# A change to a kernel

A Trainium2 kernel in raw Bass. Each change is traced through the code before it is run; then its result is given, and at the end why.

## The inputs

The reference program's inputs, by name, type and shape:

~~~text
x: float32 [64, 32, 512]
ctx_1024: float32 [64, 257, 512]
mask_Bx1x1xS2_fk0: float32 [64, 1, 1, 257]
L0_xattn_Wq: float32 [512, 512]
L0_xattn_bq: float32 [512]
L0_xattn_Wk: float32 [512, 512]
L0_xattn_bk: float32 [512]
L0_xattn_Wv: float32 [512, 512]
L0_xattn_bv: float32 [512]
L0_xattn_Wo: float32 [512, 512]
L0_xattn_bo: float32 [512]
L0_attn_in_proj_w: float32 [512, 2048]
L0_attn_conv_w: float32 [1024, 1, 4]
L0_attn_conv_b: float32 [1024]
L0_attn_x_proj_w: float32 [1024, 33]
L0_attn_dt_w: float32 [1024]
L0_attn_dt_b: float32 [1024]
L0_attn_A_log: float32 [1024, 16]
L0_attn_D: float32 [1024]
L0_attn_out_proj_w: float32 [1024, 512]
L0_ffn_w1: float32 [2048, 512]
L0_ffn_b1: float32 [2048]
L0_ffn_w2: float32 [512, 2048]
L0_ffn_b2: float32 [512]
~~~

## The kernel

This version passes the check below. Parts that the changes do not touch are left out, as marked.

~~~python
from contextlib import ExitStack
import concourse.bass as bass
from concourse import mybir
P = 128
ALU = mybir.AluOpType
ACT = mybir.ActivationFunctionType
AX = mybir.AxisListType
F32 = mybir.dt.float32
BF16 = mybir.dt.bfloat16
RMAX = bass.bass_isa.ReduceOp.max
B, S, D = 64, 32, 512
KEYS = 257
H, DEPTH = 16, 32
DI, NS, TAPS = 1024, 16, 4
FF = 2048
DC, IC, FC = D // P, DI // P, FF // P
BT = P // S
NT = B // BT
HC = P // DEPTH
KF = 2 * P
TB = 512
QSCALE = float(DEPTH) ** -0.5
NEG = -1.0e9
LN_EPS, Q_EPS = 1e-5, 1e-8
ROUND = 1.5 * 2.0 ** 23
LOWEST = -3.0e38
def wait(engine, semaphore, value):
    if isinstance(value, int) and value <= 0:
        return
    engine.wait_ge(semaphore, value)
def perceiver_kernel(nc, x, ctx_kv, mask, Wq, bq, Wk, bk, Wv, bv, Wo, bo, Win, conv_w, conv_b, Wx,
# ... lines 32 to 35 left out
    vlast_dram = nc.dram_tensor("vlast_dram", [B, D], F32, kind="Internal").ap()
    bcd_dram = nc.dram_tensor("bcd_dram", [2 * NS + 1, P], F32, kind="Internal").ap()
    x2_dram = nc.dram_tensor("x2_dram", [NT * P, D], F32, kind="Internal").ap()
    xn3_dram = nc.dram_tensor("xn3_dram", [P, DC, NT * P], F32, kind="Internal").ap()
    sw2_dram = nc.dram_tensor("sw2_dram", [1, D], F32, kind="Internal").ap()
    with ExitStack() as ctx:
        def sem(name):
            return ctx.enter_context(nc.semaphore(name))
        bank = [ctx.enter_context(nc.psum_tensor(f"bank{i}", [P, 512], F32)) for i in range(8)]
        def keep(name, shape, dt=F32):
            return ctx.enter_context(nc.sbuf_tensor(name, shape, dt))
# ... lines 47 to 50 left out
        def sb(name, shape, dt=F32):
            return first.enter_context(nc.sbuf_tensor(name, shape, dt))
        wq_sb = sb("wq_sb", [P, DC, D])
        wk_sb = sb("wk_sb", [P, DC, D])
        wv_sb = sb("wv_sb", [P, DC, D])
        wo_sb = sb("wo_sb", [P, DC, D])
        win_sb = sb("win_sb", [P, DC, 2 * DI])
# ... lines 58 to 65 left out
        ctx_sb = sb("ctx_sb", [P, 2, D])
        ctxT = sb("ctxT", [P, DC, KF])
        klastT = sb("klastT", [P, DC, B])
        KT = sb("KT", [P, DC, KEYS + 1])
        V = sb("V", [P, 2, 2, D])
# ... lines 71 to 74 left out
        PT = sb("PT", [P, 2, DC, P])
        PTl = sb("PTl", [1, DC, P])
        Qd = sb("Qd", [P, DC, BT, P])
        oT = sb("oT", [P, DC, P])
        soft = sb("soft", [P, 4, DC])
# ... lines 80 to 90 left out
        BC = sb("BC", [P, 2 * NS + 1, P])
        dA = sb("dA", [P, 2, NS * BT, S])
        hb = sb("hb", [P, NS, P])
        xpad = hb[:].rearrange("p n q -> p (n q)")[:, 0:IC * BT * (S + TAPS - 1)].rearrange(
            "p (e s) -> p e s", s=S + TAPS - 1)
        x2 = sb("x2", [P, D])
# ... lines 97 to 100 left out
        def sc(name, shape, dt=F32):
            return second.enter_context(nc.sbuf_tensor(name, shape, dt))
# ... lines 103 to 138 left out
        ctxT_psum = sem("ctxT_psum")
        ctxT_copied = sem("ctxT_copied")
        k_psum = sem("k_psum")
        k_copied = sem("k_copied")
        kcol_copied = sem("kcol_copied")
        v_psum = sem("v_psum")
        v_copied = sem("v_copied")
        qk_psum = sem("qk_psum")
        scored = sem("scored")
# ... lines 148 to 207 left out
        h_maxed = sem("h_maxed")
        hr_step = sem("hr_step")
        hq_ready = sem("hq_ready")
        y_psum = sem("y_psum")
        row_step = sem("row_step")
        row_prep = sem("row_prep")
        xb_ready = sem("xb_ready")
        f_scaled = sem("f_scaled")
        wT_copied_v = sem("wT_copied_v")
        fmax_step = sem("fmax_step")
        o_ready = sem("o_ready")
        x2_loaded = [sem("x2_loaded0"), sem("x2_loaded1")]
        out_stored = [sem("out_stored0"), sem("out_stored1")]
        block = ctx.enter_context(nc.Block())
        SCANS = [{"c": range(0, 4), "d": range(4, 7)},
                 {"a": range(7, 9), "b": range(9, 10), "c": range(10, 13), "d": range(13, 15)},
                 {"a": range(15, 17), "b": range(17, 18), "c": range(18, 21), "d": range(21, 23)},
                 {"a": range(23, 24), "b": range(24, 25), "c": range(25, 27), "d": range(27, 29),
                  "e": range(29, 30), "f": range(30, 32)}]
        DECAYS = {(0, "p"): (0,), (0, "q"): (1,), (0, "d"): (2,), (1, "b"): (3,), (1, "d"): (4,),
                  (2, "b"): (5,), (2, "d"): (6,), (3, "c"): (7,)}
        def schedule(part, engine):
            part.load_context(0)
            part.kv_transpose(0, 0)
            part.load_context(1)
            part.kv_keys(0, 0)
            part.kv_values(0, 0)
            part.ln_q(0)
            part.q_product(0)
            part.q_spread(0)
            def interval(ta, tm, tail, more):
                for b in range(BT):
                    following = ta is not None and (b < BT - 1 or more)
                    g = ta * BT + b if ta is not None else None
                    start = b == 0 and tm is not None
                    def place(name):
                        if tm is not None:
                            part.decays(tm, DECAYS.get((b, name), ()))
                            part.scans(tm, SCANS[b].get(name, ()))
                    if start:
                        part.mamba_pad(tm)
                        if tail:
                            part.mamba_gated(tm - 1)
                    if b == 0 and ta is not None:
                        part.residual(ta)
                    if ta is not None:
                        part.scores(g, ta, b)
                    if start:
                        if tail:
                            part.mamba_out(tm - 1, ta)
                        part.mamba_conv(tm)
                    elif following:
                        part.kv_transpose(g + 1, 0)
                        if not isinstance(g, int) or g + 2 < B:
                            part.load_context(g + 2)
                    place("a")
                    if ta is not None:
                        part.softmax(g)
                    if start:
                        part.mamba_gates(tm)
                        if tail:
                            part.out_sum(tm - 1)
                        part.mamba_bcd(tm, ta)
                        if following:
                            part.kv_transpose(g + 1, ta - 1)
                            if not isinstance(g, int) or g + 2 < B:
                                part.load_context(g + 2)
                        if tail:
                            part.out_norm(tm - 1)
                        part.mamba_keep(tm)
                        part.mamba_dt(tm)
                    place("b")
                    place("p")
                    if following:
                        part.kv_keys(g + 1, ta if b == 0 else 0)
                    place("q")
                    if ta is not None:
                        part.transpose_p(g, following, ta if b == 0 else 0)
                        if following:
                            part.kv_values(g + 1, (b + 1) % 2)
                    if start and tail:
                        part.out_transpose(tm - 1, tm)
                    place("c")
                    if ta is not None:
                        part.weigh_values(g, ta, b)
                        if b == 0 and more:
                            part.ln_q(ta + 1)
                        if b == BT - 1:
                            part.wo_product(ta)
                            if more:
                                part.q_product(ta + 1)
                    place("d")
                    if ta is not None and b == BT - 1:
                        part.x1_write(ta)
                        if more:
                            part.q_spread(ta + 1)
                        place("e")
                        part.mamba_norm(ta)
                        part.mamba_transpose(ta)
                        part.mamba_in(ta)
                    elif b == BT - 1:
                        place("e")
                    place("f")
            interval(0, None, False, True)
            interval(1, 0, False, True)
            with engine.Fori(2, NT - 1) as t:
                interval(t, t - 1, True, True)
            interval(NT - 1, NT - 2, True, False)
            interval(None, NT - 1, True, False)
            part.mamba_gated(NT - 1)
            part.mamba_out(NT - 1, None)
            part.out_sum(NT - 1)
            part.out_norm(NT - 1)
            part.out_transpose(NT - 1, NT - 1)
        class Part:
            def load_context(self, g): pass
            def kv_transpose(self, g, summed): pass
            def kv_keys(self, g, t): pass
            def kv_values(self, g, r): pass
            def ln_q(self, t): pass
            def q_product(self, t): pass
            def q_spread(self, t): pass
            def residual(self, t): pass
            def scores(self, g, t, b): pass
            def softmax(self, g): pass
            def transpose_p(self, g, following, t): pass
            def weigh_values(self, g, t, b): pass
            def wo_product(self, t): pass
            def x1_write(self, t): pass
            def mamba_norm(self, t): pass
            def mamba_transpose(self, t): pass
            def mamba_in(self, t): pass
            def mamba_pad(self, t): pass
            def mamba_conv(self, t): pass
            def mamba_gates(self, t): pass
            def mamba_bcd(self, t, ta): pass
            def mamba_keep(self, t): pass
            def mamba_dt(self, t): pass
            def decays(self, t, chunks): pass
            def scans(self, t, steps): pass
            def mamba_gated(self, t): pass
            def mamba_out(self, t, ta): pass
            def out_sum(self, t): pass
            def out_norm(self, t): pass
            def out_transpose(self, t, now): pass
        def tile_rows(t):
            return bass.ds(t * P, P)
        def wT_in(n):
            return bank[n % 4][:, 0:256].bitcast(BF16).rearrange("p (k q) -> p k q", k=4)
        def wT_out(n):
            if n < FC:
                return w1qT[:, :, n * P:(n + 1) * P]
            j, q = (n - FC) // 4, (n - FC) % 4
            return w2qT[:, 4 * q:4 * (q + 1), j * P:(j + 1) * P]
        def apart(engine):
            engine.sem_inc(passed, 1)
        KV_DMAS, OTHER_DMAS = 7, 12
        @block.sync
        def _(sp):
            with nc.allow_non_contiguous_dma(reason="small vectors, once"):
                sp.dma_start(idf[:], ident_f).then_inc(kv_loaded, 16)
                sp.dma_start(idb[:], ident_b).then_inc(kv_loaded, 16)
                sp.dma_start(ln_out[0:B, 0, :], ctx_kv[:, KEYS - 1, :]).then_inc(last_rows, 16)
                sp.dma_start(wv_sb[:], Wv.rearrange("(c p) n -> p c n", p=P)).then_inc(kv_loaded, 16)
                sp.dma_start(wk_sb[:], Wk.rearrange("(c p) n -> p c n", p=P)).then_inc(kv_loaded, 16)
                for i, v in enumerate((bq, bk, bv)):
                    sp.dma_start(bqkv[:, i, :], v.rearrange("(c p) -> p c", p=P)).then_inc(kv_loaded, 16)
            class Loads(Part):
                def load_context(self, g):
                    wait(sp, ctxT_psum, 2 * g)
                    sp.dma_start(ctx_sb[:], ctx_kv[g, 0:KF, :].rearrange("(h p) d -> p h d", p=P)
                                 ).then_inc(ctx_loaded, 16)
                    wait(sp, mask_scaled, g)
                    sp.dma_start(maskb[:], mask_rows[g].partition_broadcast(P)).then_inc(mask_loaded, 16)
                def transpose_p(self, g, following, t):
                    wait(sp, o_psum, g)
                    sp.dma_start(vlast[:], vlast_dram[bass.ds(g, 1), :]).then_inc(vlast_loaded, 16)
                def ln_q(self, t):
                    wait(sp, xbo_ready, t)
                    wait(sp, ln_done[0], t)
                    sp.dma_start(x_sb[:], x_rows[tile_rows(t), :]).then_inc(x_loaded, 16)
                    if isinstance(t, int) and t == 0:
                        rest_of_setup()
                def mamba_bcd(self, t, ta):
                    wait(sp, bc_loaded, 16 * t)
                    sp.wait_ge(bcd_copied, t + 1)
                    sp.dma_start(bcd_dram, bcd[:]).then_inc(bcd_stored, 16)
                    sp.wait_ge(bcd_stored, 16 * (t + 1))
                    apart(sp)
                    wait(sp, scan_step, 4 * IC * t)
                    sp.dma_start(BC[:], bcd_dram.partition_broadcast(P)).then_inc(bc_loaded, 16)
                def out_sum(self, t):
                    sp.wait_ge(x2_ready, t + 1)
                    apart(sp)
                    sp.dma_start(x2_dram[tile_rows(t), :], x2[:]).then_inc(x2_stored, 16)
                def out_transpose(self, t, now):
                    sp.wait_ge(xn3T_copied, t + 1)
                    apart(sp)
                    sp.dma_start(xn3_dram[:, :, tile_rows(t)], xn3T[:]).then_inc(xn3_stored, 16)
# ... lines 407 to 448 left out
        def _(pe):
# ... lines 450 to 455 left out
            for c in range(DC):
                pe.matmul(bank[1][0:B, :], hb[:, c, 0:B], wv_sb[:, c, :], start=(c == 0), stop=(c == DC - 1))
            for m in range(DC):
                for c in range(DC):
                    last = pe.matmul(bank[2][:, m * B:(m + 1) * B], wk_sb[:, c, m * P:(m + 1) * P], hb[:, c, 0:B],
                                     start=(c == 0), stop=(c == DC - 1))
            last.then_inc(last_psum, 1)
            pe.wait_ge(setup, 2)
            class Products(Part):
                def kv_transpose(self, g, summed):
                    wait(pe, v_copied, 2 * g)
                    pe.wait_ge(ctx_loaded, 16 * (g + 1))
                    for h in range(2):
                        if h == 1:
                            wait(pe, x2_ready, summed)
                        for c in range(DC):
                            last = pe.transpose(bank[h][:, c * P:(c + 1) * P], ctx_sb[:, h, c * P:(c + 1) * P], idf[:])
                        last.then_inc(ctxT_psum, 1)
                def kv_keys(self, g, t):
                    pe.wait_ge(ctxT_copied, 2 * (g + 1))
                    wait(pe, x1_ready, t)
                    for j in range(2):
                        for m in (2 * j, 2 * j + 1):
                            for c in range(DC):
                                last = pe.matmul(bank[2 + j][:, (m % 2) * KF:(m % 2 + 1) * KF],
                                                 wk_sb[:, c, m * P:(m + 1) * P], ctxT[:, c, :],
                                                 start=(c == 0), stop=(c == DC - 1))
                        last.then_inc(k_psum, 1)
                def kv_values(self, g, r):
                    for h in range(2):
                        for c in range(DC):
                            last = pe.matmul(bank[h][:], ctxT[:, c, h * P:(h + 1) * P], wv_sb[:, c, :],
                                             start=(c == 0), stop=(c == DC - 1))
                        last.then_inc(v_psum, 1)
                def scores(self, g, t, b):
                    if b == 0:
                        pe.wait_ge(qd_ready, HC * (t + 1))
                    pe.wait_ge(k_copied, DC * (g + 1))
                    pe.wait_ge(kcol_copied, g + 1)
                    for m in range(DC):
                        if m == 1:
                            wait(pe, o_copied, HC * g)
                        if m >= 2:
                            pe.wait_ge(scored, DC * g + m - 1)
                        pe.matmul(bank[4 + m % 2][:, 0:KEYS], Qd[:, m, b, :], KT[:, m, 0:KEYS],
                                  start=True, stop=True).then_inc(qk_psum, 1)
                def transpose_p(self, g, following, t):
                    pe.wait_ge(p_ready, DC * (g + 1))
                    if following:
                        pe.wait_ge(k_copied, DC * (g + 2))
                    wait(pe, bcd_copied, t)
                    for h in range(2):
                        for m in range(DC):
                            last = pe.transpose(bank[2 + h][:, m * P:(m + 1) * P], Pr[:, m, h * P:(h + 1) * P], idf[:])
                        last.then_inc(pt_psum, 1)
                    for m in range(DC):
                        last = pe.transpose(bank[4][0:1, m * P:(m + 1) * P], Pr[:, m, KF:KEYS], idf[:])
                    last.then_inc(pt_psum, 1)
                def weigh_values(self, g, t, b):
                    r = b % 2
                    pe.wait_ge(v_copied, 2 * (g + 1))
                    pe.wait_ge(pt_copied, 2 * (g + 1))
                    pe.wait_ge(pt1_copied, g + 1)
                    pe.wait_ge(vlast_loaded, 16 * (g + 1))
                    for m in range(DC):
                        o = bank[5][:, m * P:(m + 1) * P]
                        for h in range(2):
                            pe.matmul(o, V[:, r, h, m * P:(m + 1) * P], PT[:, h, m, :], start=(h == 0), stop=False)
                        last = pe.matmul(o, vlast[0:1, m * P:(m + 1) * P], PTl[0:1, m, :], start=False, stop=True)
                    last.then_inc(o_psum, 1)
                def wo_product(self, t):
                    pe.wait_ge(o_copied, HC * BT * (t + 1))
                    for m in range(DC):
                        last = pe.matmul(bank[2][:], oT[:, m, :], wo_sb[:, m, :], start=(m == 0), stop=(m == DC - 1))
                    last.then_inc(wo_psum, 1)
                def q_product(self, t):
                    pe.wait_ge(ln_done[0], t + 1)
                    if isinstance(t, int) and t == 0:
                        pe.wait_ge(k_copied, DC)
                        pe.wait_ge(wq_scaled, 2)
                    for c in range(DC):
                        last = pe.transpose(bank[3][:, c * P:(c + 1) * P], ln_out[:, 0, c * P:(c + 1) * P], idf[:])
                    last.then_inc(xnT_psum, 1)
                    pe.wait_ge(xnT_copied, t + 1)
                    for m in range(DC):
                        for c in range(DC):
                            last = pe.matmul(bank[4][:, m * P:(m + 1) * P], wq_sb[:, c, m * P:(m + 1) * P],
                                             xnT[:, c, :], start=(c == 0), stop=(c == DC - 1))
                    last.then_inc(q_psum, 1)
                def mamba_transpose(self, t):
                    pe.wait_ge(ln_done[1], t + 1)
                    wait(pe, zs_ready, 2 * t)
                    if not (isinstance(t, int) and t < 2):
                        pe.wait_ge(xn3T_copied, t - 1)
                    for c in range(DC):
                        last = pe.transpose(bank[6][:, c * P:(c + 1) * P], ln_out[:, 1, c * P:(c + 1) * P], idf[:])
                    last.then_inc(xn2T_psum, 1)
                def in_product(self, q):
                    for e in range(4):
                        for c in range(DC):
                            n = (4 * q + e) * P
                            last = pe.matmul(bank[7 - q % 2][:, e * P:(e + 1) * P], win_sb[:, c, n:n + P],
                                             xn2T[:, c, :], start=(c == 0), stop=(c == DC - 1))
                    last.then_inc(in_psum, 1)
                def mamba_in(self, t):
                    pe.wait_ge(xn2T_copied, t + 1)
                    self.in_product(0)
                    self.in_product(1)
                def mamba_gates(self, t):
                    for q in (2, 3):
                        pe.wait_ge(xpad_ready, 2 * t + q - 1)
                        self.in_product(q)
                def mamba_bcd(self, t, ta):
                    pe.wait_ge(xs_ready, t + 1)
                    if ta is not None:
                        pe.wait_ge(scored, DC * (ta * BT + 1))
                    for c in range(IC):
                        last = pe.matmul(bank[4][0:2 * NS + 1, 0:P], wx_sb[:, c, :], xs[:, c, :],
                                         start=(c == 0), stop=(c == IC - 1))
                    last.then_inc(bcd_psum, 1)
                def mamba_out(self, t, ta):
                    pe.wait_ge(y_ready, t + 1)
                    pe.wait_ge(v_copied, 2 * (ta * BT + 1) if ta is not None else 2 * B)
                    for c in range(IC):
                        last = pe.matmul(bank[1][:], zs[:, c, :], wout_sb[:, c, :], start=(c == 0), stop=(c == IC - 1))
                    last.then_inc(out_psum, 1)
                def out_transpose(self, t, now):
                    pe.wait_ge(ln_done[2], t + 1)
                    pe.wait_ge(zs_ready, 2 * now + 2)
                    for c in range(DC):
                        last = pe.transpose(bank[6][:, c * P:(c + 1) * P], ln_out[:, 2, c * P:(c + 1) * P], idf[:])
                    last.then_inc(xn3T_psum, 1)
            schedule(Products(), pe)
            pe.wait_ge(xn3T_copied, NT)
            for n in range(2 * FC):
                pe.wait_ge(w_quantised, 1 if n < FC else 2)
                if n >= 4:
                    pe.wait_ge(wT_copied_v if n % 2 else wT_copied, (n - 4) // 2 + 1)
                for k in range(4):
                    src = (w1q[:, n, k * P:(k + 1) * P] if n < FC
                           else w2q[:, (n - FC) // 4, (4 * ((n - FC) % 4) + k) * P:(4 * ((n - FC) % 4) + k + 1) * P])
                    last = pe.transpose(bank[n % 4][:, 64 * k:64 * (k + 1)].bitcast(BF16), src, idb[:])
                last.then_inc(wT_psum, 1)
# ... lines 599 to 613 left out
                    for k in range(FC):
                        last = pe.matmul(bank[r][:], hq[:, r, k, :], w2qT[:, k, :], start=(k == 0), stop=(k == FC - 1))
                    last.then_inc(y_psum, 1)
        @block.scalar
        def _(act):
            act.wait_ge(kv_loaded, 16 * KV_DMAS)
            act.wait_ge(setup_pool, 2)
            class Functions(Part):
                def kv_keys(self, g, t):
                    wait(act, qk_psum, DC * g)
                    for m in range(DC):
                        act.wait_ge(k_psum, 2 * g + m // 2 + 1)
                        act.activation(KT[:, m, 0:KF], bank[2 + m // 2][:, (m % 2) * KF:(m % 2 + 1) * KF],
                                       ACT.Identity, bias=bqkv[:, 1, m:m + 1]).then_inc(k_copied, 1)
                def kv_values(self, g, r):
                    wait(act, o_psum, g - 1)
                    for h in range(2):
                        act.wait_ge(v_psum, 2 * g + h + 1)
                        act.copy(V[:, r, h, :], bank[h][:]).then_inc(v_copied, 1)
                def ln_q(self, t):
                    if isinstance(t, int) and t == 0:
                        act.wait_ge(w_loaded, 16 * OTHER_DMAS)
                        act.activation(A_sb[:], A_sb[:], ACT.Exp).then_inc(setup_act, 1)
                def q_product(self, t):
                    act.wait_ge(xnT_psum, t + 1)
                    wait(act, q_psum, t)
                    act.copy(xnT[:].rearrange("p c q -> p (c q)"), bank[3][:]).then_inc(xnT_copied, 1)
                def softmax(self, g):
                    act.wait_ge(neg_ready, g + 1)
                    for m in range(DC):
                        act.activation(Pr[:, m, :], Pr[:, m, :], ACT.Exp, bias=soft[:, 1, m:m + 1],
                                       accum_out=soft[:, 2, m:m + 1]).then_inc(exp_done, 1)
                def transpose_p(self, g, following, t):
                    act.wait_ge(pt_psum, 3 * g + 2)
                    act.copy(PT[:, 1].rearrange("p m q -> p (m q)"), bank[3][:]).then_inc(pt1_copied, 1)
                def mamba_transpose(self, t):
                    act.wait_ge(xn2T_psum, t + 1)
                    wait(act, in_psum, 4 * t)
                    act.copy(xn2T[:].rearrange("p c q -> p (c q)"), bank[6][:]).then_inc(xn2T_copied, 1)
                def mamba_pad(self, t):
                    wait(act, scan_step, 4 * IC * t)
                    for q in range(2):
                        act.wait_ge(in_psum, 4 * t + q + 1)
                        act.copy(xpad[:, 16 * q:16 * (q + 1), TAPS - 1:],
                                 bank[7 - q][:].rearrange("p (e s) -> p e s", s=S)).then_inc(xpad_ready, 1)
                def mamba_gates(self, t):
                    act.wait_ge(conv_done, TAPS * IC * (t + 1))
                    act.activation(xs[:], xs[:], ACT.Silu).then_inc(xs_ready, 1)
                    wait(act, out_psum, t)
                    for q in range(2):
                        act.wait_ge(in_psum, 4 * t + q + 3)
                        act.activation(zs[:, 4 * q:4 * (q + 1), :].rearrange("p e q -> p (e q)"), bank[7 - q][:],
                                       ACT.Silu).then_inc(zs_ready, 1)
                def mamba_dt(self, t):
                    act.wait_ge(dt_step, 9 * t + 8)
                    act.activation(hb[:, 0:IC, :], dt[:], ACT.Abs).then_inc(dt_act, 1)
                    act.wait_ge(dt_act, 3 * t + 1)
                    act.activation(hb[:, 0:IC, :], hb[:, 0:IC, :], ACT.Exp, scale=-1.0).then_inc(dt_act, 1)
                    act.wait_ge(dt_act, 3 * t + 2)
                    act.activation(hb[:, 0:IC, :], hb[:, 0:IC, :], ACT.Ln, bias=1.0).then_inc(dt_act, 1)
                def decays(self, t, chunks):
                    if 0 in chunks:
                        act.wait_ge(dt_step, 9 * t + 9)
                    for c in chunks:
                        wait(act, scan_step, 4 * IC * t + (4 * (c - 2) + 2 if c >= 2 else 0))
                        for n in range(NS):
                            last = act.activation(
                                dA[:, c % 2, n * BT:(n + 1) * BT, 1:],
                                dt[:, c, :].rearrange("p (b s) -> p b s", s=S)[:, :, 1:],
                                ACT.Exp, scale=A_sb[:, c, n:n + 1])
                        last.then_inc(dA_ready, 1)
                def out_transpose(self, t, now):
                    act.wait_ge(xn3T_psum, t + 1)
                    if not (isinstance(t, int) and t == 0):
                        act.wait_ge(xn3_stored, 16 * t)
                    act.copy(xn3T[:].rearrange("p c q -> p (c q)"), bank[6][:]).then_inc(xn3T_copied, 1)
            schedule(Functions(), act)
            for n in range(0, 2 * FC, 2):
                act.wait_ge(wT_psum, n + 1)
                act.copy(wT_out(n), wT_in(n)).then_inc(wT_copied, 1)
            act.sem_inc(h_ready, 8)
            act.wait_ge(f_scaled, 1)
# ... lines 696 to 707 left out
        def _(pool):
# ... lines 709 to 711 left out
            def rstd(i, t):
                pool.wait_ge(ln_stat[i], 2 * (t + 1))
                apart(pool)
                pool.tensor_scalar(stats[:, i, 8:9], stats[:, i, 7:8], LN_EPS, None, ALU.add).then_inc(ln_rstd[i], 1)
                pool.wait_ge(ln_rstd[i], 2 * t + 1)
                pool.tensor_tensor(stats[:, i, 9:10], stats[:, i, 8:9], consts[:, 0:1], ALU.pow).then_inc(ln_rstd[i], 1)
            class Side(Part):
                def kv_keys(self, g, t):
                    wait(pool, qk_psum, DC * g)
                    wait(pool, scored, DC * g)
                    pool.wait_ge(setup, 2)
                    pool.tensor_copy(KT[:, :, KF:KEYS], klastT[:, :, bass.ds(g, 1)]).then_inc(kcol_copied, 1)
                    pool.wait_ge(mask_loaded, 16 * (g + 1))
                    apart(pool)
                    pool.tensor_scalar(maskn[:], maskb[:], NEG, 1.0, ALU.mult, ALU.mult).then_inc(mask_scaled, 1)
                def ln_q(self, t):
                    rstd(0, t)
                def residual(self, t):
                    if isinstance(t, int):
                        pool.wait_ge(w_loaded, 16 * OTHER_DMAS)
                    pool.wait_ge(x_loaded, 16 * (t + 1))
                    wait(pool, x1_ready, t)
                    pool.tensor_tensor(xbo[:], x_sb[:], bo_sb[:], ALU.add).then_inc(xbo_ready, 1)
                def mamba_norm(self, t):
                    rstd(1, t)
                def mamba_pad(self, t):
                    wait(pool, scan_step, 4 * IC * t)
                    pool.wait_ge(last_psum, 1)
                    apart(pool)
                    pool.memset(xpad[:, :, 0:TAPS - 1], 0.0).then_inc(xpad_zeroed, 1)
                def out_norm(self, t):
                    rstd(2, t)
                def mamba_keep(self, t):
                    wait(pool, x2_stored, 16 * t)
                    wait(pool, ln_done[2], t)
                    pool.wait_ge(x1_ready, t + 1)
                    apart(pool)
                    pool.tensor_copy(x2[:], x1[:]).then_inc(x1_kept, 1)
# ... lines 750 to 760 left out
        def _(dve):
# ... lines 762 to 769 left out
            dve.tensor_tensor(klastT[:], bank[2][:, 0:DC * B].rearrange("p (m b) -> p m b", b=B),
                              bqkv[:, 1, :].unsqueeze(2).broadcast_to([P, DC, B]), ALU.add).then_inc(setup, 1)
            def layernorm(i, t, rows, used, count):
                dve.bn_stats(stats[:, i, 0:6], rows).then_inc(ln_stat[i], 1)
                dve.wait_ge(ln_stat[i], 2 * t + 1)
                apart(dve)
                dve.bn_aggr(stats[:, i, 6:8], stats[:, i, 0:6]).then_inc(ln_stat[i], 1)
                dve.wait_ge(ln_stat[i], 2 * t + 2)
                dve.wait_ge(ln_rstd[i], 2 * (t + 1))
                wait(dve, used, count)
                dve.tensor_scalar(ln_out[:, i, :], rows, stats[:, i, 6:7], stats[:, i, 9:10],
                                  ALU.subtract, ALU.mult).then_inc(ln_done[i], 1)
            class Elementwise(Part):
                def kv_transpose(self, g, summed):
                    wait(dve, v_psum, 2 * g)
                    for h in range(2):
                        dve.wait_ge(ctxT_psum, 2 * g + h + 1)
                        dve.tensor_copy(ctxT[:, :, h * P:(h + 1) * P],
                                        bank[h][:].rearrange("p (c q) -> p c q", q=P)).then_inc(ctxT_copied, 1)
                def ln_q(self, t):
                    dve.wait_ge(x_loaded, 16 * (t + 1))
                    layernorm(0, t, x_sb[:], xnT_psum, t)
                    if isinstance(t, int) and t == 0:
                        dve.wait_ge(w_loaded, 16 * OTHER_DMAS)
                        dve.tensor_scalar(wq_sb[:], wq_sb[:], QSCALE, None, ALU.mult).then_inc(wq_scaled, 1)
                        dve.tensor_scalar(bqkv[:, 0, :], bqkv[:, 0, :], QSCALE, None, ALU.mult).then_inc(wq_scaled, 1)
                        dve.wait_ge(wq_scaled, 2)
                        dve.wait_ge(setup_act, 1)
                        dve.tensor_scalar(A_sb[:], A_sb[:], -1.0, None, ALU.mult).then_inc(setup_own, 1)
                        dve.wait_ge(setup_own, 2)
                def q_spread(self, t):
                    dve.wait_ge(q_psum, t + 1)
                    wait(dve, qk_psum, DC * BT * t)
                    for j in range(HC):
                        rows = slice(j * DEPTH, (j + 1) * DEPTH)
                        dve.tensor_tensor(
                            Qd[rows, :, :, j * S:(j + 1) * S],
                            bank[4][rows, :].rearrange("p (m b q) -> p m b q", m=DC, b=BT),
                            bqkv[rows, 0, :].unsqueeze(2).unsqueeze(3).broadcast_to([DEPTH, DC, BT, S]),
                            ALU.add).then_inc(qd_ready, 1)
                def scores(self, g, t, b):
                    wait(dve, pt_psum, 3 * g)
                    dve.wait_ge(mask_scaled, g + 1)
                    apart(dve)
                    for m in range(DC):
                        dve.wait_ge(qk_psum, DC * g + m + 1)
                        apart(dve)
                        dve.tensor_tensor_reduce(Pr[:, m, :], bank[4 + m % 2][:, 0:KEYS], maskn[:], 1.0, LOWEST,
                                                 ALU.add, ALU.max, soft[:, 0, m:m + 1]).then_inc(scored, 1)
                    dve.wait_ge(scored, DC * (g + 1))
                    dve.tensor_scalar(soft[:, 1, :], soft[:, 0, :], -1.0, None, ALU.mult).then_inc(neg_ready, 1)
                def softmax(self, g):
                    dve.wait_ge(exp_done, DC * (g + 1))
                    dve.reciprocal(soft[:, 3, :], soft[:, 2, :]).then_inc(recip_done, 1)
                    dve.wait_ge(recip_done, g + 1)
                    for m in range(DC):
                        dve.tensor_scalar(Pr[:, m, :], Pr[:, m, :], soft[:, 3, m:m + 1], None, ALU.mult).then_inc(p_ready, 1)
                def transpose_p(self, g, following, t):
                    dve.wait_ge(pt_psum, 3 * g + 1)
                    dve.tensor_copy(PT[:, 0].rearrange("p m q -> p (m q)"), bank[2][:]).then_inc(pt_copied, 1)
                    dve.wait_ge(pt_psum, 3 * g + 3)
                    dve.tensor_copy(PTl[:].rearrange("p m q -> p (m q)"), bank[4][0:1, :]).then_inc(pt_copied, 1)
                def weigh_values(self, g, t, b):
                    dve.wait_ge(o_psum, g + 1)
                    if b == 0:
                        wait(dve, wo_psum, t)
                    for j in range(HC):
                        rows = slice(j * DEPTH, (j + 1) * DEPTH)
                        dve.tensor_tensor(
                            oT[rows, :, b * S:(b + 1) * S],
                            bank[5][rows, :].rearrange("p (m q) -> p m q", m=DC)[:, :, j * S:(j + 1) * S],
                            bqkv[rows, 2, :].unsqueeze(2).broadcast_to([DEPTH, DC, S]), ALU.add).then_inc(o_copied, 1)
                def x1_write(self, t):
                    dve.wait_ge(wo_psum, t + 1)
                    dve.wait_ge(xbo_ready, t + 1)
                    wait(dve, x1_kept, t)
                    dve.tensor_tensor(x1[:], bank[2][:], xbo[:], ALU.add).then_inc(x1_ready, 1)
                def mamba_norm(self, t):
                    dve.wait_ge(x1_ready, t + 1)
                    if isinstance(t, int):
                        dve.wait_ge(vlast_stored, 16)
                    layernorm(1, t, x1[:], xn2T_psum, t)
                def mamba_conv(self, t):
                    dve.wait_ge(xpad_zeroed, t + 1)
                    for half in range(2):
                        for k in range(TAPS):
                            for c in range(4 * half, 4 * half + 4):
                                acc = xs[:, c, :].rearrange("p (b s) -> p b s", s=S)
                                src = xpad[:, c * BT:(c + 1) * BT, TAPS - 1 - k:TAPS - 1 - k + S]
                                tap = convw[:, c, TAPS - 1 - k:TAPS - k]
                                if k == 0:
                                    dve.wait_ge(xpad_ready, 2 * t + half + 1)
                                    dve.tensor_scalar(acc, src, tap, chan[:, 0, c:c + 1],
                                                      ALU.mult, ALU.add).then_inc(conv_done, 1)
                                else:
                                    dve.wait_ge(conv_done, TAPS * IC * t + TAPS * 4 * half + 4 * (k - 1) + c % 4 + 1)
                                    dve.scalar_tensor_tensor(acc, src, tap, acc, ALU.mult, ALU.add).then_inc(conv_done, 1)
                def mamba_bcd(self, t, ta):
                    dve.wait_ge(bcd_psum, t + 1)
                    wait(dve, bcd_stored, 16 * t)
                    dve.tensor_copy(bcd[:], bank[4][0:2 * NS + 1, 0:P]).then_inc(bcd_copied, 1)
                def mamba_dt(self, t):
                    dve.wait_ge(bc_loaded, 16 * (t + 1))
                    wait(dve, dA_ready, IC * t)
                    for c in range(IC):
                        dve.tensor_scalar(dt[:, c, :], BC[:, 2 * NS, :], chan[:, 1, c:c + 1], chan[:, 2, c:c + 1],
                                          ALU.mult, ALU.add).then_inc(dt_step, 1)
                    dve.wait_ge(dt_act, 3 * (t + 1))
                    dve.scalar_tensor_tensor(dt[:], dt[:], 0.0, hb[:, 0:IC, :], ALU.max, ALU.add).then_inc(dt_step, 1)
                    dve.wait_ge(dt_step, 9 * (t + 1))
                    dve.wait_ge(xs_ready, t + 1)
                    dve.tensor_tensor(u[:], dt[:], xs[:], ALU.mult).then_inc(u_ready, 1)
                def scans(self, t, steps):
                    flat = hb[:].rearrange("p n q -> p (n q)")
                    for k in steps:
                        c = k // 4
                        if k == 0:
                            dve.wait_ge(u_ready, t + 1)
                        else:
                            dve.wait_ge(scan_step, 4 * IC * t + k)
                        if k % 4 == 0:
# ... lines 891 to 896 left out
                        elif k % 4 == 2:
                            ins = dve.tensor_tensor(hb[:], hb[:], BC[:, NS:2 * NS, :], ALU.mult)
                        else:
                            ins = dve.tensor_reduce(u[:, c, :], hb[:].rearrange("p n q -> p q n"), AX.X, ALU.add)
                        ins.then_inc(scan_step, 1)
                def mamba_gated(self, t):
                    dve.wait_ge(scan_step, 4 * IC * (t + 1))
                    for c in range(IC):
                        dve.scalar_tensor_tensor(u[:, c, :], xs[:, c, :], chan[:, 3, c:c + 1], u[:, c, :],
                                                 ALU.mult, ALU.add).then_inc(y_step, 1)
                    dve.wait_ge(y_step, IC * (t + 1))
                    dve.wait_ge(zs_ready, 2 * (t + 1))
                    dve.tensor_tensor(zs[:], u[:], zs[:], ALU.mult).then_inc(y_ready, 1)
                def out_sum(self, t):
                    dve.wait_ge(out_psum, t + 1)
                    dve.wait_ge(x1_kept, t + 1)
                    dve.tensor_tensor(x2[:], bank[1][:], x2[:], ALU.add).then_inc(x2_ready, 1)
                def out_norm(self, t):
                    dve.wait_ge(x2_ready, t + 1)
                    layernorm(2, t, x2[:], xn3T_psum, t)
                    dve.wait_ge(ln_done[2], t + 1)
                    dve.tensor_reduce(xmax[:, 1:2], ln_out[:, 2, :], AX.X, ALU.max).then_inc(max_step, 1)
                    dve.wait_ge(max_step, 2 * t + 1)
                    dve.tensor_tensor(xmax[:, 0:1], xmax[:, 0:1], xmax[:, 1:2], ALU.max).then_inc(max_step, 1)
# ... lines 921 to 923 left out
            def step(instruction):
                steps[0] += 1
                instruction.then_inc(fstep, 1)
                dve.wait_ge(fstep, steps[0])
# ... lines 928 to 950 left out
            step(dve.reciprocal(fg[:, 2:3], fg[:, 1:2]))
            step(dve.tensor_scalar(fs[:, 5, :], fs[:, 1, :], fg[:, 1:2], None, ALU.mult))
            step(dve.reciprocal(fs[:, 6, :], fs[:, 5, :]))
            step(dve.tensor_tensor(fs[:, 7, :], fs[:, 0, :], fs[:, 6, :], ALU.mult))
# ... lines 955 to 975 left out
            dve.wait_ge(sw2_loaded, 32)
            dve.tensor_scalar(srow, srow, fg[:, 5:6], None, ALU.mult).then_inc(row_prep, 1)
            dve.wait_ge(row_prep, 1)
            dve.reciprocal(orow[:, 0, :], srow).then_inc(row_prep, 1)
# ... lines 980 to 987 left out
            with dve.Fori(0, NT // 2) as i:
                for r in range(2):
                    dve.wait_ge(hr_step, 2 * i + r + 1)
                    dve.wait_ge(row_step, 2 * i + r + 1)
                    dve.tensor_scalar(hq[:, r], h_sb[:, :, tile_rows(2 * i + r)], ROUND, None,
                                      ALU.subtract).then_inc(hq_ready, 1)
                for r in range(2):
# ... lines 995 to 1000 left out
_INS = ["x", "ctx_1024", "mask_Bx1x1xS2_fk0"] + ["L0_xattn_" + n for n in (
# ... lines 1002 to 1004 left out
def kernel(**inputs):
# ... lines 1006 to 1014 left out
    for name, a in given:
        arrays[f"in_{name}_dram"] = a
        args.append(nc.dram_tensor(f"in_{name}_dram", a.shape, _mybir.dt.from_np(a.dtype), kind="ExternalInput").ap())
    args.append(nc.dram_tensor("out_0_dram", (B, S, D), _mybir.dt.float32, kind="ExternalOutput").ap())
# ... lines 1019 to 1022 left out
~~~

## The check

Each version is built for the chip and then run in the instruction-level simulator with its race detector on. The run must end, and the outputs must be finite and agree with the reference within bounds. A version can fail by a data race, a semaphore race, a deadlock, NaN or inf, wrong values, a read of memory that it has not written, or a refusal by the build. The simulator fills memory that was never written with NaN and refuses most reads of bytes that still belong to an earlier tile.

## Change 1, to the kernel above

~~~diff
--- before.py
+++ after.py
@@ -219,19 +219,20 @@
         x2_loaded = [sem("x2_loaded0"), sem("x2_loaded1")]
         out_stored = [sem("out_stored0"), sem("out_stored1")]
         block = ctx.enter_context(nc.Block())
-        SCANS = [{"c": range(0, 4), "d": range(4, 7)},
-                 {"a": range(7, 9), "b": range(9, 10), "c": range(10, 13), "d": range(13, 15)},
-                 {"a": range(15, 17), "b": range(17, 18), "c": range(18, 21), "d": range(21, 23)},
-                 {"a": range(23, 24), "b": range(24, 25), "c": range(25, 27), "d": range(27, 29),
-                  "e": range(29, 30), "f": range(30, 32)}]
-        DECAYS = {(0, "p"): (0,), (0, "q"): (1,), (0, "d"): (2,), (1, "b"): (3,), (1, "d"): (4,),
-                  (2, "b"): (5,), (2, "d"): (6,), (3, "c"): (7,)}
+        SCANS = [{"p": range(0, 4), "d": range(4, 5)},
+                 {"a": range(5, 6), "b": range(6, 7), "c": range(7, 9), "d": range(9, 12)},
+                 {"a": range(12, 13), "b": range(13, 14), "c": range(14, 16), "d": range(16, 19)},
+                 {"a": range(19, 20), "b": range(20, 21), "c": range(21, 23), "d": range(23, 27),
+                  "e": range(27, 28), "f": range(28, 32)}]
+        DECAYS = {(0, "p"): (0,), (0, "q"): (1,), (1, "b"): (2,), (1, "c"): (3,), (2, "b"): (4,),
+                  (2, "c"): (5,), (3, "b"): (6,), (3, "d"): (7,)}
         def schedule(part, engine):
             part.load_context(0)
             part.kv_transpose(0, 0)
             part.load_context(1)
+            part.kv_values(0, 0, 0)
+            part.kv_values(0, 0, 1)
             part.kv_keys(0, 0)
-            part.kv_values(0, 0)
             part.ln_q(0)
             part.q_product(0)
             part.q_spread(0)
@@ -272,38 +273,44 @@
                             part.kv_transpose(g + 1, ta - 1)
                             if not isinstance(g, int) or g + 2 < B:
                                 part.load_context(g + 2)
+                    place("b")
+                    if following and not start:
+                        part.kv_values(g + 1, (b + 1) % 2, 0)
+                    if ta is not None:
+                        part.transpose_p(g, ta if b == 0 else 0)
+                    if following:
+                        if start:
+                            part.kv_values(g + 1, (b + 1) % 2, 0)
+                        part.kv_values(g + 1, (b + 1) % 2, 1)
+                    place("c")
+                    if ta is not None:
+                        part.weigh_values(g, ta, b)
+                    if start:
                         if tail:
                             part.out_norm(tm - 1)
                         part.mamba_keep(tm)
                         part.mamba_dt(tm)
-                    place("b")
                     place("p")
                     if following:
                         part.kv_keys(g + 1, ta if b == 0 else 0)
                     place("q")
-                    if ta is not None:
-                        part.transpose_p(g, following, ta if b == 0 else 0)
-                        if following:
-                            part.kv_values(g + 1, (b + 1) % 2)
                     if start and tail:
                         part.out_transpose(tm - 1, tm)
-                    place("c")
                     if ta is not None:
-                        part.weigh_values(g, ta, b)
                         if b == 0 and more:
                             part.ln_q(ta + 1)
                         if b == BT - 1:
-                            part.wo_product(ta)
+                            part.wo_product(ta, more)
                             if more:
                                 part.q_product(ta + 1)
                     place("d")
                     if ta is not None and b == BT - 1:
                         part.x1_write(ta)
+                        part.mamba_norm(ta)
+                        part.mamba_transpose(ta)
+                        place("e")
                         if more:
                             part.q_spread(ta + 1)
-                        place("e")
-                        part.mamba_norm(ta)
-                        part.mamba_transpose(ta)
                         part.mamba_in(ta)
                     elif b == BT - 1:
                         place("e")
@@ -323,16 +330,16 @@
             def load_context(self, g): pass
             def kv_transpose(self, g, summed): pass
             def kv_keys(self, g, t): pass
-            def kv_values(self, g, r): pass
+            def kv_values(self, g, r, h): pass
             def ln_q(self, t): pass
             def q_product(self, t): pass
             def q_spread(self, t): pass
             def residual(self, t): pass
             def scores(self, g, t, b): pass
             def softmax(self, g): pass
-            def transpose_p(self, g, following, t): pass
+            def transpose_p(self, g, t): pass
             def weigh_values(self, g, t, b): pass
-            def wo_product(self, t): pass
+            def wo_product(self, t, more): pass
             def x1_write(self, t): pass
             def mamba_norm(self, t): pass
             def mamba_transpose(self, t): pass
@@ -379,7 +386,7 @@
                                  ).then_inc(ctx_loaded, 16)
                     wait(sp, mask_scaled, g)
                     sp.dma_start(maskb[:], mask_rows[g].partition_broadcast(P)).then_inc(mask_loaded, 16)
-                def transpose_p(self, g, following, t):
+                def scores(self, g, t, b):
                     wait(sp, o_psum, g)
                     sp.dma_start(vlast[:], vlast_dram[bass.ds(g, 1), :]).then_inc(vlast_loaded, 16)
                 def ln_q(self, t):
@@ -472,7 +479,6 @@
                             last = pe.transpose(bank[h][:, c * P:(c + 1) * P], ctx_sb[:, h, c * P:(c + 1) * P], idf[:])
                         last.then_inc(ctxT_psum, 1)
                 def kv_keys(self, g, t):
-                    pe.wait_ge(ctxT_copied, 2 * (g + 1))
                     wait(pe, x1_ready, t)
                     for j in range(2):
                         for m in (2 * j, 2 * j + 1):
@@ -481,12 +487,12 @@
                                                  wk_sb[:, c, m * P:(m + 1) * P], ctxT[:, c, :],
                                                  start=(c == 0), stop=(c == DC - 1))
                         last.then_inc(k_psum, 1)
-                def kv_values(self, g, r):
-                    for h in range(2):
-                        for c in range(DC):
-                            last = pe.matmul(bank[h][:], ctxT[:, c, h * P:(h + 1) * P], wv_sb[:, c, :],
-                                             start=(c == 0), stop=(c == DC - 1))
-                        last.then_inc(v_psum, 1)
+                def kv_values(self, g, r, h):
+                    pe.wait_ge(ctxT_copied, 2 * (g + 1))
+                    for c in range(DC):
+                        last = pe.matmul(bank[h][:], ctxT[:, c, h * P:(h + 1) * P], wv_sb[:, c, :],
+                                         start=(c == 0), stop=(c == DC - 1))
+                    last.then_inc(v_psum, 1)
                 def scores(self, g, t, b):
                     if b == 0:
                         pe.wait_ge(qd_ready, HC * (t + 1))
@@ -499,10 +505,8 @@
                             pe.wait_ge(scored, DC * g + m - 1)
                         pe.matmul(bank[4 + m % 2][:, 0:KEYS], Qd[:, m, b, :], KT[:, m, 0:KEYS],
                                   start=True, stop=True).then_inc(qk_psum, 1)
-                def transpose_p(self, g, following, t):
+                def transpose_p(self, g, t):
                     pe.wait_ge(p_ready, DC * (g + 1))
-                    if following:
-                        pe.wait_ge(k_copied, DC * (g + 2))
                     wait(pe, bcd_copied, t)
                     for h in range(2):
                         for m in range(DC):
@@ -523,15 +527,17 @@
                             pe.matmul(o, V[:, r, h, m * P:(m + 1) * P], PT[:, h, m, :], start=(h == 0), stop=False)
                         last = pe.matmul(o, vlast[0:1, m * P:(m + 1) * P], PTl[0:1, m, :], start=False, stop=True)
                     last.then_inc(o_psum, 1)
-                def wo_product(self, t):
+                def wo_product(self, t, more):
                     pe.wait_ge(o_copied, HC * BT * (t + 1))
+                    if more:
+                        pe.wait_ge(k_copied, DC * BT * (t + 1) + DC // 2)
                     for m in range(DC):
                         last = pe.matmul(bank[2][:], oT[:, m, :], wo_sb[:, m, :], start=(m == 0), stop=(m == DC - 1))
                     last.then_inc(wo_psum, 1)
                 def q_product(self, t):
                     pe.wait_ge(ln_done[0], t + 1)
+                    pe.wait_ge(k_copied, DC * (BT * t + 1))
                     if isinstance(t, int) and t == 0:
-                        pe.wait_ge(k_copied, DC)
                         pe.wait_ge(wq_scaled, 2)
                     for c in range(DC):
                         last = pe.transpose(bank[3][:, c * P:(c + 1) * P], ln_out[:, 0, c * P:(c + 1) * P], idf[:])
@@ -625,11 +631,10 @@
                         act.wait_ge(k_psum, 2 * g + m // 2 + 1)
                         act.activation(KT[:, m, 0:KF], bank[2 + m // 2][:, (m % 2) * KF:(m % 2 + 1) * KF],
                                        ACT.Identity, bias=bqkv[:, 1, m:m + 1]).then_inc(k_copied, 1)
-                def kv_values(self, g, r):
+                def kv_values(self, g, r, h):
                     wait(act, o_psum, g - 1)
-                    for h in range(2):
-                        act.wait_ge(v_psum, 2 * g + h + 1)
-                        act.copy(V[:, r, h, :], bank[h][:]).then_inc(v_copied, 1)
+                    act.wait_ge(v_psum, 2 * g + h + 1)
+                    act.copy(V[:, r, h, :], bank[h][:]).then_inc(v_copied, 1)
                 def ln_q(self, t):
                     if isinstance(t, int) and t == 0:
                         act.wait_ge(w_loaded, 16 * OTHER_DMAS)
@@ -643,7 +648,7 @@
                     for m in range(DC):
                         act.activation(Pr[:, m, :], Pr[:, m, :], ACT.Exp, bias=soft[:, 1, m:m + 1],
                                        accum_out=soft[:, 2, m:m + 1]).then_inc(exp_done, 1)
-                def transpose_p(self, g, following, t):
+                def transpose_p(self, g, t):
                     act.wait_ge(pt_psum, 3 * g + 2)
                     act.copy(PT[:, 1].rearrange("p m q -> p (m q)"), bank[3][:]).then_inc(pt1_copied, 1)
                 def mamba_transpose(self, t):
@@ -781,7 +786,7 @@
                                   ALU.subtract, ALU.mult).then_inc(ln_done[i], 1)
             class Elementwise(Part):
                 def kv_transpose(self, g, summed):
-                    wait(dve, v_psum, 2 * g)
+                    wait(dve, k_psum, 2 * g)
                     for h in range(2):
                         dve.wait_ge(ctxT_psum, 2 * g + h + 1)
                         dve.tensor_copy(ctxT[:, :, h * P:(h + 1) * P],
@@ -824,7 +829,7 @@
                     dve.wait_ge(recip_done, g + 1)
                     for m in range(DC):
                         dve.tensor_scalar(Pr[:, m, :], Pr[:, m, :], soft[:, 3, m:m + 1], None, ALU.mult).then_inc(p_ready, 1)
-                def transpose_p(self, g, following, t):
+                def transpose_p(self, g, t):
                     dve.wait_ge(pt_psum, 3 * g + 1)
                     dve.tensor_copy(PT[:, 0].rearrange("p m q -> p (m q)"), bank[2][:]).then_inc(pt_copied, 1)
                     dve.wait_ge(pt_psum, 3 * g + 3)
~~~

### Trace

1. The diff, in order.
- SCANS and DECAYS are redistributed (`dA`, `hb`, `u`, `scan_step`, `dA_ready`).
- The preamble runs both values halves before `kv_keys` (banks 0 to 3).
- The interval puts values, `transpose_p` and `weigh_values` before `out_norm`/`mamba_keep`/`mamba_dt`, and `kv_keys` after them. `mamba_norm` and `mamba_transpose` move before place "e" and `q_spread`.
- Stubs get new signatures.
- The SP `vlast` load moves from `transpose_p` to `scores`.
- PE: the `ctxT_copied` wait moves from keys to values. `transpose_p` loses `k_copied >= DC*(g+2)`. `wo_product` and `q_product` gain `k_copied` waits.
- ACT: values are split by half.
- DVE: `kv_transpose` waits `k_psum` instead of `v_psum`.

2. Scans and decays. The steps run 0-3, 4 | 5, 6, 7-8, 9-11 | 12, 13, 14-15, 16-18 | 19, 20, 21-22, 23-26, 27, 28-31: 32 steps, each once, in order. Chunks 0 to 7 also appear once each. Chunk c waits `4*(c-2)+2`.
- Chunk 2 at (1,b) needs 2; four steps are done in b=0.
- Chunk 3 at (1,c) needs 6; step 5 ran at (1,a).
- Chunk 4 at (2,b) needs 10; step 9 is in (1,d).
- Chunk 5 at (2,c) needs 14; step 13 is in (2,b).
- Chunk 6 at (3,b) needs 18; step 17 is in (2,d).
- Chunk 7 at (3,d) needs 22; step 21 is in (3,c).

The first step of each of chunks 2 to 7 (8, 12, 16, 20, 24, 28) comes no earlier than its decay in the schedule. The `scans` lines for k%4 of 0 and 1 are partly left out. Place "p" follows `mamba_dt`, and step 0 waits `u_ready >= t+1`. No cycle appears.

3. Can `ctxT` be overwritten while it is read? The DVE copy for g waits `k_psum >= 2*g`, so both key halves of g-1 are done. Values of g-1 now precede keys of g-1 on PE, in the preamble as well. The Trainium skill (TensorE) states that matmuls start and complete in program order, so `k_psum` covers both readers. For reading, keys have lost their own wait, but values(g+1) runs `pe.wait_ge(ctxT_copied, 2 * (g + 1))` earlier on the same engine. For g=0 that threshold is 2 and both halves are copied. Ordered.

4. Banks 0 and 1. Values h=0 may overwrite bank 0 only after DVE has read both transposes, and the wait on both halves stands in each call. The next transpose waits `v_copied >= 2*g`. `mamba_out` takes bank 1 after `v_copied >= 2*(ta*BT+1)`; at ta=1 that is 10, the values of g=4, and g=5 starts later. `kv_transpose(5, 0)` has summed 0, and interval 1 has no tail. At ta=2 summed is 1, and `x2_ready` reaches 1 in `out_sum(0)`, which DVE performs before its copies.

5. Banks 2 and 3: does `transpose_p(g)` meet unread keys now that its wait is gone? Keys(g+1) now come later. The keys of g were drained because `scores(g)` waited `k_copied >= DC*(g+1)`. At b=0, bank 2 may also hold the Wo product of ta-1, and `x1_ready` is awaited only in the later `kv_keys`. However, `transpose_p` waits `p_ready >= DC*(g+1)`. DVE gives that after `mamba_norm(ta-1)`, which itself waits `x1_ready`, so the bank 2 read had completed. For bank 3, PE waited `xnT_copied` inside `q_product`.

Keys(g+1) then overwrite PT's sources. `weigh_values(g)` stands before them on PE and waits `pt_copied >= 2*(g+1)` and `pt1_copied >= g+1`, which covers banks 2, 3 and 4.

6. `wo_product(t)` follows keys of BT*(t+1). For t=0 the wait is 16+2=18: sixteen copies for g=0..3 plus m=0,1 of g=4, exactly the two in bank 2. `q_product(1)` waits 4*(4+1)=20, so bank 3 is drained. A middle trip t=7 gives 130 and then 132. At t=15, `more` is false and no keys follow; bank 2 was last read under `pt_copied`. The preamble `q_product(0)` waits 4, available from `kv_keys(0, 0)`.

7. Bank 4. `mamba_bcd` waits for all scores; `transpose_p` waits `bcd_copied >= ta`, and the tile tm=ta-1 makes that count. `q_product` follows the PTl copy. `q_spread` is later, but the next PE writer of bank 4, `scores` at b=0, waits `qd_ready >= HC*(t+1)`. Delaying `q_spread` exposes nothing.

8. Bank 6. `out_transpose(tm-1)` makes `xn3T_copied` equal tm, which `mamba_transpose(ta)` requires as ta-1. `mamba_in` waits `xn2T_copied` before bank 6 is rewritten. DVE normalises before place "e", and ACT's chunk 7 precedes its `xn2T` copy; DVE had reached step 21 before that. No circular wait.

9. `V` and `PT`. ACT writes V for g+1 after `o_psum >= g`, when weigh(g-1), the last reader of slot (b+1)%2, is done. At g=0 the threshold is negative and V is unused. PT for g is written after transposes that follow weigh(g-1) on PE, so the in-order rule covers that.

10. Does `vlast` hang or load too early? In `scores(g)` SP waits `o_psum >= g`, so the row's last reader has finished. PE weighs after `vlast_loaded >= 16*(g+1)`. Had the load stayed behind `load_context(g+2)`, SP would wait for `mask_scaled = g+2`, given by Pool's keys(g+1). At a tail start Pool first waits in `rstd(2)` for DVE's `out_norm`, now after weigh(g), which needs `vlast`. The move to `scores` breaks that cycle.

The first load still follows SP's `ln_q(0)` and `rest_of_setup()`. The store into `vlast_dram` and its wait are not printed. For this first load, the SP waits skipped by the move concern contexts and masks, and the printed lines tie neither to that store.

11. Start case with tail, ta=2, g=8, tm=1.
- SP: vlast(8), out_sum(0), BC, then load_context(10).
- PE: scores, mamba_out(0), gates, bcd, transpose(9), transpose_p(8), values(9), weigh(8), keys(9).
- DVE: scores, conv, softmax, out_sum, bcd, ctxT, PT copies, oT, out_norm(0), dt.
- ACT: gates, PT half, V halves, dt, chunk 0, KT.
- Pool: rstd(2), keep, column and mask of 9.

`mamba_keep(1)` needs `x2_stored` 16 and `ln_done[2]` 1, both available. Pool's mask for 9 needs `mask_loaded` 160, whose DMA was issued in the previous interval. SP's load_context(10) waits for `mask_scaled` 10, which Pool's keys(9) gives only later, but vlast(8) stands before it on SP; every other wait points to something earlier.

12. Tail with ta None: places "b" and "c" at b=0 are empty, and `out_norm`, keep and dt precede "p". `mamba_out(NT-2, None)` waits 128, the full V count. All signatures and overrides match the new calls.

13. No fault was found. The riskiest new access is `transpose_p` over bank 2 after `wo_product`, closed by `p_ready` together with DVE's own `x1_ready` wait. The unseen `vlast_dram` store is the remaining uncertainty. The forecast is that the version runs to the end with correct values.

Verdict before the run: it passes the check (chance of passing: 87 in 100).

### Result

The version passed the check.

## Why change 1 passed

A near version deadlocked:

~~~text
DeadlockException: Deadlock detected!
simulate(): machine quiescent with 41 timeline(s) still parked — deadlock:
  core 0 I-1400: parked on SemWait { wait: SyncWait { sync_type: semaphore, id: 118, ant_name: Some("vlast_loaded"), wait_mode: sem_ge_reg, wait_value: None, wait_reg: Some("PE_tmp_1397") }, receive_overhead_ns: 29 }
  core 0 I-3008: parked on SemWait { wait: SyncWait { sync_type: semaphore, id: 166, ant_name: Some("dt_step"), wait_mode: sem_ge_reg, wait_value: None, wait_reg: Some("Activation_tmp_3005") }, receive_overhead_ns: 8 }
[cut]
~~~

From that version to this one:

~~~diff
--- before.py
+++ after.py
@@ -387,5 +387,5 @@
                     wait(sp, mask_scaled, g)
                     sp.dma_start(maskb[:], mask_rows[g].partition_broadcast(P)).then_inc(mask_loaded, 16)
-                def transpose_p(self, g, t):
+                def scores(self, g, t, b):
                     wait(sp, o_psum, g)
                     sp.dma_start(vlast[:], vlast_dram[bass.ds(g, 1), :]).then_inc(vlast_loaded, 16)
~~~

The easiest place to break was the `vlast` load. Had SP kept it in `transpose_p`, the new order would close a ring in an interval with a tail. SP would reach `load_context(g+2)` first and wait there for `mask_scaled` to reach g+2, which Pool's `kv_keys(g+1)` supplies. Pool gets there only after `rstd(2, tm-1)`, which waits on `ln_stat[2]` from DVE's `out_norm`. This change puts `out_norm` behind `weigh_values(g)`, where DVE waits for `o_psum >= g+1`. PE produces that only after `pe.wait_ge(vlast_loaded, 16 * (g + 1))`, and the load would sit behind SP's stalled wait.

The near version's message fits: PE is parked on `vlast_loaded` (I-1400), and Activation on `dt_step` (I-3008), because DVE's `mamba_dt` also follows `weigh_values`. Both waits use registers, which points to the `Fori` body, whose first trip, t=2, is the first interval with a tail. The Pool and SP waits are cut from the message, so that part of the ring is likely, read from the code.

With `def scores(self, g, t, b)` on SP, the load is issued before that `load_context`. Its `wait(sp, o_psum, g)` needs only the previous weighing, which also frees `vlast`. The deciding rule comes from the code: each engine meets its waits in `schedule` order.

On a chip. No chip run of this version is shown, and a pass in the simulator leaves that open.

The trace in hindsight. Step 10 decided it: it derives the same ring, which the printed part of the near version's message fits, and says why the move breaks it. Step 11 places it at ta=2, the first tail.

False, step 2: "four steps are done in b=0". `"p": range(0, 4)` and `"d": range(4, 5)` give five; chunk 2 needs only 2, so its conclusion stands. Step 4 gives `mamba_out` a threshold of 10 at ta=1, but interval 1 has no tail and makes no such call; the first is at ta=2, where the threshold is 18, the values of g=8, and the conclusion again stands.

The store into `vlast_dram` (step 10) and the first two scan instructions of each chunk (step 2) rest on left-out lines. The pass settles both for the simulator run. Step 13 ranks bank 2 as riskiest, though its closing waits hold; the `vlast` load was the place the near version broke.

To carry over. When a reorder moves one engine's work behind a product that needs a DMA, check that the queue issuing that DMA does not first wait on something which that moved work must release, tracing an interval where every optional part, such as the tail, is active.
